# A change to a kernel

A Trainium2 kernel in Tile for eight cores. Each change is traced through the code before it is run; then its result is given, and at the end why.

## The reference

~~~python
import numpy as np
import jax
import jax.numpy as jnp
def _softmax(x, axis=-1):
    return jax.nn.softmax(x, axis=axis)
def _gelu(x):
    return jax.nn.gelu(x, approximate=True)
def _silu(x):
    return jax.nn.silu(x)
def _sigmoid(x):
    return jax.nn.sigmoid(x)
def _layernorm(x, axis=-1, eps=1e-05):
    m = jnp.mean(x, axis=axis, keepdims=True)
    v = jnp.var(x, axis=axis, keepdims=True)
    return (x - m) / jnp.sqrt(v + eps)
def _scatter_add(tgt, idx, src, axis=0):
    return tgt.at[idx].add(src)
def _segment_sum(src, seg, n):
    return jax.ops.segment_sum(src, seg, n)
kernel_name = 'mk_sandwich_d1_jaxref_r4_703b8e'
def setup_float32(seed: int=0):
    np.random.seed(seed)
    _w = jnp.asarray
    def _L0_attn_setup():
        import jax, jax.numpy as jnp
        import numpy as np
        B, L, D_MODEL, D_STATE = (8, 1024, 256, 64)
        key = jax.random.key(0)
        k1, k2, k3, k4 = jax.random.split(key, 4)
        u = jax.random.normal(k1, (B, L, D_MODEL), dtype=jnp.float32)
        A_log = jnp.log(jnp.arange(1, D_STATE + 1, dtype=jnp.float32))
        D = jax.random.normal(k2, (D_MODEL,), dtype=jnp.float32)
        C_re = jax.random.normal(k3, (D_MODEL, D_STATE), dtype=jnp.float32)
        C_im = jax.random.normal(k4, (D_MODEL, D_STATE), dtype=jnp.float32)
        log_dt = jnp.log(jnp.full((D_MODEL,), 0.01, dtype=jnp.float32))
        return {'u': u, 'A_log': A_log, 'D': D, 'C_re': C_re, 'C_im': C_im, 'log_dt': log_dt}
    _L0_attn_in = _L0_attn_setup()
    def _L0_ffn_setup():
        import jax, jax.numpy as jnp
        import numpy as np
        E = 8
        K = 2
        DIM = 256
        DFF = 512
        def _moe(x, Wg, bg, w1, w2):
            B, S, D = x.shape
            t = x.reshape(-1, D)
            logits = t @ Wg.T + bg
            probs = jax.nn.softmax(logits, axis=-1)
            topw, topi = jax.lax.top_k(probs, K)
            topw = topw / jnp.sum(topw, axis=-1, keepdims=True)
            combine = jnp.sum(jax.nn.one_hot(topi, E, dtype=t.dtype) * topw[..., None], axis=1)
            def body(acc, packed):
                w1e, w2e, ce = packed
                h = t @ w1e.T
                gate, up = jnp.split(h, 2, axis=-1)
                a = jax.nn.silu(gate) * up
                o = a @ w2e.T
                return (acc + ce[:, None] * o, None)
            out, _ = jax.lax.scan(body, jnp.zeros_like(t), (w1, w2, combine.T))
            return out.reshape(B, S, D)
        key = jax.random.key(0)
        ks = jax.random.split(key, 5)
        B, S = (4, 512)
        x = jax.random.normal(ks[0], (B, S, DIM), dtype=jnp.float32)
        Wg = jax.random.normal(ks[1], (E, DIM), dtype=jnp.float32) * 0.02
        bg = jax.random.normal(ks[2], (E,), dtype=jnp.float32) * 0.02
        w1 = jax.random.normal(ks[3], (E, DFF, DIM), dtype=jnp.float32) * 0.02
        w2 = jax.random.normal(ks[4], (E, DIM, DFF // 2), dtype=jnp.float32) * 0.02
        return {'x': x, 'Wg': Wg, 'bg': bg, 'w1': w1, 'w2': w2}
    _L0_ffn_in = _L0_ffn_setup()
    _d = {'L0_attn_u': _L0_attn_in['u'], 'L0_attn_A_log': _L0_attn_in['A_log'], 'L0_attn_D': _L0_attn_in['D'], 'L0_attn_C_re': _L0_attn_in['C_re'], 'L0_attn_C_im': _L0_attn_in['C_im'], 'L0_attn_log_dt': _L0_attn_in['log_dt'], 'L0_ffn_Wg': _L0_ffn_in['Wg'], 'L0_ffn_bg': _L0_ffn_in['bg'], 'L0_ffn_w1': _L0_ffn_in['w1'], 'L0_ffn_w2': _L0_ffn_in['w2']}
    _x0 = _d['L0_attn_u']
    _d['L0_attn_u'] = jax.random.normal(jax.random.fold_in(jax.random.key(0), 1), (8, 2048, 256), dtype=_x0.dtype)
    del _x0
    return _d
def reference_float32(L0_attn_u, L0_attn_A_log, L0_attn_D, L0_attn_C_re, L0_attn_C_im, L0_attn_log_dt, L0_ffn_Wg, L0_ffn_bg, L0_ffn_w1, L0_ffn_w2):
    def _L0_attn_ref(u, A_log, D, C_re, C_im, log_dt):
        import jax, jax.numpy as jnp
        import numpy as np
        B, L, D_MODEL, D_STATE = (8, 1024, 256, 64)
        L_ = u.shape[1]
        dt = jnp.exp(log_dt)
        A = -jnp.exp(A_log)
        t = jnp.arange(L_, dtype=u.dtype)
        at = dt[:, None, None] * A[None, None, :] * t[None, :, None]
        K = jnp.einsum('mn,mln->ml', C_re, jnp.exp(at))
        u_f = jnp.fft.rfft(u.transpose(0, 2, 1), n=2 * L_)
        k_f = jnp.fft.rfft(K, n=2 * L_)
        y = jnp.fft.irfft(u_f * k_f, n=2 * L_)[..., :L_]
        return y.transpose(0, 2, 1) + u * D
    def _L0_ffn_ref(x, Wg, bg, w1, w2):
        import jax, jax.numpy as jnp
        import numpy as np
        E = 8
        K = 2
        DIM = 256
        DFF = 512
        def _moe(x, Wg, bg, w1, w2):
            B, S, D = x.shape
            t = x.reshape(-1, D)
            logits = t @ Wg.T + bg
            probs = jax.nn.softmax(logits, axis=-1)
            topw, topi = jax.lax.top_k(probs, K)
            topw = topw / jnp.sum(topw, axis=-1, keepdims=True)
            combine = jnp.sum(jax.nn.one_hot(topi, E, dtype=t.dtype) * topw[..., None], axis=1)
            def body(acc, packed):
                w1e, w2e, ce = packed
                h = t @ w1e.T
                gate, up = jnp.split(h, 2, axis=-1)
                a = jax.nn.silu(gate) * up
                o = a @ w2e.T
                return (acc + ce[:, None] * o, None)
            out, _ = jax.lax.scan(body, jnp.zeros_like(t), (w1, w2, combine.T))
            return out.reshape(B, S, D)
        return _moe(x, Wg, bg, w1, w2)
    x = L0_attn_u
    x = x + _layernorm(_L0_attn_ref(_layernorm(x, axis=-1), L0_attn_A_log, L0_attn_D, L0_attn_C_re, L0_attn_C_im, L0_attn_log_dt), axis=-1)
    x = x + _layernorm(_L0_ffn_ref(_layernorm(x, axis=-1), L0_ffn_Wg, L0_ffn_bg, L0_ffn_w1, L0_ffn_w2), axis=-1)
    return x
_drawn_inputs = setup_float32
def setup_float32(seed=0):
    import zlib
    import numpy as np
    out = dict(_drawn_inputs(seed))
    spreads = {'L0_attn_log_dt': (-4.605170249938965, 0.2)}
    factors = {}
    for name, (base, spread) in spreads.items():
        noise = np.random.default_rng([zlib.crc32(name.encode()), seed]).standard_normal(out[name].shape)
        drawn = base * np.exp(spread * noise) if base else spread * noise
        out[name] = jnp.asarray(drawn.astype(out[name].dtype))
    for name, factor in factors.items():
        out[name] = (out[name] * factor).astype(out[name].dtype)
    return out
def setup_inputs():
    return {k: jnp.asarray(v).astype(jnp.bfloat16) for k, v in setup_float32(0).items()}
def reference(**inputs):
    out = reference_float32(**{k: v.astype(jnp.float32) for k, v in inputs.items()})
    return jax.tree.map(lambda v: v.astype(jnp.bfloat16), out)
~~~

## The kernel

This version passes the check below.

~~~python
import numpy as np
import concourse.bass as bass
import concourse.tile as tile
from concourse import mybir
F32 = mybir.dt.float32
F16 = mybir.dt.float16
BF16 = mybir.dt.bfloat16
ALU = mybir.AluOpType
ACTF = mybir.ActivationFunctionType
AX = mybir.AxisListType
PSUM = bass.MemoryType.PSUM
DRAM = bass.MemoryType.DRAM
GROUPS = [list(range(8))]
P = 128
NCH = 16
MC = 32
NS = 64
EPS = 1e-5
def input_shard_spec():
    ax = ("core_a", "core_b", "hbm")
    return {
        "L0_attn_u": (ax, None, None),
        "L0_attn_D": (ax,),
        "L0_attn_C_re": (ax, None),
        "L0_attn_log_dt": (ax,),
        "L0_ffn_w1": (ax, None, None),
        "L0_ffn_w2": (ax, None, None),
    }
def kernel(tc, ins, outs):
    nc = tc.nc
    out = outs[0]
    u = ins["L0_attn_u"]
    V, S, G, T = nc.vector, nc.scalar, nc.gpsimd, nc.tensor
    from contextlib import ExitStack
    with ExitStack() as es:
        cp = es.enter_context(tc.tile_pool(name="const", bufs=1))
        big = es.enter_context(tc.tile_pool(name="big", bufs=1))
        sm = es.enter_context(tc.tile_pool(name="small", bufs=3))
        wk = es.enter_context(tc.tile_pool(name="work", bufs=3))
        cvs = ExitStack()
        cv = cvs.enter_context(tc.tile_pool(name="conv", bufs=1))
        CW = 128 + 255 + 129 + 1 + 128 + 256
        cst = np.zeros((P, CW), np.float16)
        cst[:, 0:128] = np.eye(P)
        cst[np.arange(P), 128 + 127 - np.arange(P)] = 1.0
        cst[:, 383:512] = np.arange(129)[None, :]
        cst[:, 512] = -(127.0 - np.arange(P))
        cst[0, 513] = 1.0
        cst[0, 641 : 641 + 64] = 1.0
        cst[0, 641 + 128 + 64 : 641 + 256] = 1.0
        cst_t = nc.inline_tensor(cst, name="c_all")
        c16 = cp.tile([P, CW], F16, name="c16")
        xt = big.tile([P, NCH, 256], BF16, name="xt")
        prow = cp.tile([1, 128], BF16, name="prow")
        cd = cp.tile([MC, 2, NS], BF16, name="cd")
        S.dma_start(out=prow[:, 0:64], in_=ins["L0_attn_A_log"][:].rearrange("(o m) -> o m", o=1))
        S.dma_start(out=prow[:, 64:96], in_=ins["L0_attn_log_dt"][:].rearrange("(o m) -> o m", o=1))
        nc.sync.dma_start(out=xt[:, 0:4, :], in_=u[0, 0:512, :].rearrange("(c p) d -> p c d", p=P))
        G.dma_start(out=c16[:], in_=cst_t[:, :])
        S.dma_start(
            out=cd[:], in_=ins["L0_attn_C_re"][:, :].unsqueeze(1).to_broadcast([MC, 2, NS])
        )
        S.dma_start(out=prow[:, 96:128], in_=ins["L0_attn_D"][:].rearrange("(o m) -> o m", o=1))
        for g in range(1, 4):
            nc.sync.dma_start(
                out=xt[:, 4 * g : 4 * g + 4, :],
                in_=u[0, 512 * g : 512 * (g + 1), :].rearrange("(c p) d -> p c d", p=P),
            )
        w1n = cp.tile([P, 4, 256], BF16, name="w1n")
        nc.sync.dma_start(out=w1n[:], in_=ins["L0_ffn_w1"][0].rearrange("(b p) d -> p b d", p=P))
        w2n = cp.tile([P, 2, 256], BF16, name="w2n")
        nc.sync.dma_start(out=w2n[:], in_=ins["L0_ffn_w2"][0].rearrange("(b p) k -> p b k", p=P))
        wgn = cp.tile([8, 256], BF16, name="wgn")
        nc.sync.dma_start(out=wgn[:], in_=ins["L0_ffn_Wg"][:, :])
        bgb = cp.tile([P, 8], BF16, name="bgb")
        nc.sync.dma_start(out=bgb[:], in_=ins["L0_ffn_bg"][:].partition_broadcast(P))
        S.preload_act_table_set("natural_log_exp_and_others")
        idh = c16[:, 0:128]
        jbig = c16[:, 128:383]
        iota = c16[:, 383:512]
        row0 = c16[0:1, 513:641]
        half = [c16[0:1, 641:769], c16[0:1, 769:897]]
        eps_t = cp.tile([P, 1], F32, name="eps_t")
        V.memset(eps_t[:], EPS)
        ones = cp.tile([1, P], BF16, name="ones")
        V.memset(ones[:], 1.0)
        E1 = cv.tile([P, 16, 2, P], F16, name="E1")
        Gz = cv.tile([P, 16, 2, P], F16, name="Gz")
        AQ = cv.tile([P, 16, 8, 16], F32, name="AQ")
        aq = cv.tile([P, 16], F32, name="aq")
        um = cv.tile([P, 8, 17, MC], F16, name="um")
        T0 = cv.tile([P, MC, P], F16, name="T0")
        cnz = cv.tile([P, 16, 2], F16, name="cnz")
        V.memset(um[:, :, 0, :], 0.0)
        V.memset(E1[:, :, 0, 64:128], 0.0)
        V.memset(E1[:, :, 1, 0:64], 0.0)
        V.memset(Gz[64:128, :, 0, :], 0.0)
        V.memset(Gz[0:64, :, 1, :], 0.0)
        V.memset(AQ[:, :, :, 0:1], 0.0)
        V.memset(cnz[:], 0.0)
        def ln_consts(stats, n, want_nmr=True):
            sme = sm.tile([P, n], F32, name="sme")
            V.tensor_tensor(sme[:], stats[:, :, 1], stats[:, :, 4], op=ALU.add)
            dme = sm.tile([P, n], F32, name="dme")
            V.tensor_tensor(dme[:], stats[:, :, 1], stats[:, :, 4], op=ALU.subtract)
            vs = sm.tile([P, n], F32, name="vs")
            V.tensor_tensor(vs[:], stats[:, :, 2], stats[:, :, 5], op=ALU.add)
            d2 = sm.tile([P, n], F32, name="d2")
            V.scalar_tensor_tensor(d2[:], dme[:], 0.25, dme[:], op0=ALU.mult, op1=ALU.mult)
            var = sm.tile([P, n], F32, name="var")
            V.scalar_tensor_tensor(var[:], vs[:], 1.0 / 256, d2[:], op0=ALU.mult, op1=ALU.add)
            return sme, var
        def rstd_act(var, n):
            lv = sm.tile([P, n], F32, name="lv")
            S.activation(lv[:], var[:], ACTF.Ln, bias=eps_t[:])
            rs = sm.tile([P, n], F32, name="rs")
            S.activation(rs[:], lv[:], ACTF.Exp, scale=-0.5)
            return rs
        MAGIC = float(0x5F3759DF)
        def rstd_dve(var, n):
            v = sm.tile([P, n], F32, name="nv")
            V.tensor_scalar(v[:], var[:], EPS, None, op0=ALU.add)
            y = sm.tile([P, n], F32, name="ny")
            V.tensor_scalar(
                y[:].bitcast(mybir.dt.int32), v[:].bitcast(mybir.dt.int32), -0.5, MAGIC, op0=ALU.mult, op1=ALU.add
            )
            for _ in range(3):
                a = sm.tile([P, n], F32, name="na")
                V.scalar_tensor_tensor(a[:], y[:], -0.5, y[:], op0=ALU.mult, op1=ALU.mult)
                b = sm.tile([P, n], F32, name="nb")
                V.tensor_tensor(b[:], a[:], v[:], op=ALU.mult)
                y2 = sm.tile([P, n], F32, name="ny")
                V.scalar_tensor_tensor(y2[:], b[:], 1.5, y[:], op0=ALU.add, op1=ALU.mult)
                y = y2
            return y
        def neg_mean_rstd(sme, rs, n):
            nm = sm.tile([P, n], F32, name="nm%d" % n)
            V.scalar_tensor_tensor(nm[:], sme[:], -0.5, rs[:], op0=ALU.mult, op1=ALU.mult)
            return nm
        ENG = mybir.EngineType
        ms = tc.manual_schedule(engines={ENG.PE, ENG.Activation, ENG.DVE})
        ms.__enter__()
        kp = cvs.enter_context(tc.tile_pool(name="kprep", bufs=1))
        kps_ = ExitStack()
        kpp = kps_.enter_context(tc.tile_pool(name="kps", bufs=1, space=PSUM))
        tpp = kps_.enter_context(tc.tile_pool(name="tpp", bufs=3, space=PSUM))
        pp = kpp.tile([P, 160], F32, name="pp")
        T.matmul(pp[:, 0:96], ones[:], prow[:, 0:96], start=True, stop=True)
        T.matmul(pp[0:64, 96:97], prow[:, 0:64], ones[:, 0:1], start=True, stop=True)
        T.matmul(pp[64:128, 96:97], prow[:, 0:64], ones[:, 0:1], start=True, stop=True)
        for h in range(2):
            T.matmul(
                pp[:, 97:113], half[h], prow[:, 64:96].rearrange("p (q h) -> p h q", h=2)[:, h, :],
                start=(h == 0), stop=(h == 1),
            )
        ep = kp.tile([P, 113], F32, name="ep")
        S.activation(ep[:], pp[:, 0:113], ACTF.Exp)
        lamb, dtb, lamc, dtp = ep[:, 0:64], ep[:, 64:96], ep[:, 96:97], ep[:, 97:113]
        neg = kp.tile([P, 1], F32, name="neg")
        G.tensor_copy(neg[:], c16[:, 512:513])
        idb = cp.tile([P, P], BF16, name="idb")
        G.tensor_copy(idb[:], idh)
        cwp = kpp.tile([P, MC + 16], BF16, name="cwp")
        ctp = cwp[:, 0:MC]
        T.transpose(ctp, cd[:].rearrange("m h n -> m (h n)"), idb[0:MC, 0:MC])
        nld = kp.tile([P, 16], F32, name="nld")
        Z = kp.tile([P, 16, 129], F32, name="Z")
        W = kp.tile([P, 16, 2, NS], F32, name="W")
        xs = cv.tile([P, 8, NCH, MC], F16, name="xs")
        wall = big.tile([P, 8, 1536], BF16, name="wall")
        wsrc = big.tile([P, 1536], BF16, name="wsrc")
        wps = kpp.tile([P, 12, P], BF16, name="wps")
        EX = kp.tile([P, 16, 129], F16, name="EX")
        kth = kp.tile([P, MC], F16, name="kth")
        wgT = cp.tile([P, 2, 8], F16, name="wgT")
        wgp = cwp[:, MC:].rearrange("p (h e) -> p h e", h=2)
        rs_, nm_, sv = {}, {}, {}
        def ln1_stats(g):
            st = sm.tile([P, 4, 6], F32, name="st1")
            for k in range(4):
                V.bn_stats(st[:, k, :], xt[:, 4 * g + k, :])
            sv[g] = ln_consts(st, 4)
        def ln1_rstd(g):
            rs_[g] = rstd_act(sv[g][1], 4)
        def ln1_nm(g):
            nm_[g] = neg_mean_rstd(sv[g][0], rs_[g], 4)
        def ln1_norm(g, k, eng):
            c = 4 * g + k
            dst = xs[:, :, c, :]
            src = xt[:, c, :].rearrange("p (s m) -> p s m", s=8)
            if eng == 0:
                V.tensor_scalar(dst, src, rs_[g][:, k : k + 1], nm_[g][:, k : k + 1], op0=ALU.mult, op1=ALU.add)
            else:
                S.activation(dst, src, ACTF.Identity, scale=rs_[g][:, k : k + 1], bias=nm_[g][:, k : k + 1])
        ln1_stats(0)
        ln1_rstd(0)
        V.tensor_scalar(nld[:], dtp, lamc, -1.0, op0=ALU.mult, op1=ALU.mult)
        G.tensor_tensor(
            Z[:],
            nld[:].unsqueeze(2).to_broadcast([P, 16, 129]),
            iota.unsqueeze(1).to_broadcast([P, 16, 129]),
            op=ALU.mult,
        )
        S.activation(aq[:], nld[:], ACTF.Exp, scale=128.0)
        ctv = ctp.rearrange("p (q h) -> p q h", h=2)
        V.tensor_copy(cnz[0:64, :, 0], ctv[0:64, :, 0])
        V.tensor_copy(cnz[64:128, :, 1], ctv[64:128, :, 1])
        ln1_stats(1)
        ln1_rstd(1)
        ln1_nm(0)
        ln1_norm(0, 0, 0)
        ln1_norm(0, 1, 0)
        ln1_norm(0, 2, 1)
        ln1_norm(0, 3, 1)
        G.tensor_tensor(
            W[:].rearrange("p q h n -> p (q h) n"),
            dtb.unsqueeze(2).to_broadcast([P, MC, NS]),
            lamb.unsqueeze(1).to_broadcast([P, MC, NS]),
            op=ALU.mult,
        )
        for h in range(2):
            for b in range(4):
                T.transpose(wps[:, 4 * h + b, :], w1n[:, b, 128 * h : 128 * h + 128], idb[:])
        for kb in range(2):
            for b in range(2):
                T.transpose(wps[:, 8 + 2 * kb + b, :], w2n[:, b, 128 * kb : 128 * kb + 128], idb[:])
        for h in range(2):
            T.transpose(wgp[:, h, :], wgn[:, 128 * h : 128 * h + 128], idb[0:8, 0:8])
        ln1_stats(2)
        ln1_rstd(2)
        ln1_nm(1)
        ln1_norm(1, 0, 0)
        ln1_norm(1, 1, 0)
        ln1_norm(1, 2, 1)
        ln1_norm(1, 3, 1)
        S.activation(EX[:, 0:8, :], Z[:, 0:8, :], ACTF.Exp)
        ln1_stats(3)
        ln1_rstd(3)
        ln1_nm(2)
        ln1_norm(2, 0, 0)
        ln1_norm(2, 1, 0)
        ln1_norm(2, 2, 0)
        ln1_norm(2, 3, 1)
        S.activation(EX[:, 8:16, :], Z[:, 8:16, :], ACTF.Exp)
        ln1_nm(3)
        ln1_norm(3, 0, 0)
        ln1_norm(3, 1, 0)
        ln1_norm(3, 2, 0)
        ln1_norm(3, 3, 1)
        kps = pp[:, 128:160]
        T.matmul(kps, row0, prow[:, 96:128], start=True, stop=False)
        for q in range(16):
            T.matmul(kps[:, 2 * q : 2 * q + 2], EX[:, q, 0:128], cnz[:, q, :], start=False, stop=(q == 15))
        V.tensor_copy(kth[:], kps)
        V.tensor_copy(wgT[:], wgp)
        S.activation(wsrc[:], wps[:].rearrange("p a b -> p (a b)"), ACTF.Copy)
        S.activation(E1[:, :, 0, 0:64], W[:, :, 0, :], ACTF.Exp, scale=neg[:])
        S.activation(E1[:, :, 1, 64:128], W[:, :, 1, :], ACTF.Exp, scale=neg[:])
        with tc.collective(replica_groups=GROUPS, shared_outs=[um[:], wall[:]], sems=2) as cx:
            i1 = cx.remote_dma_broadcast_einops(
                um[:, :, 1:17, :], xs[:], remote_sem=cx.sems[0], rearrange="R p S c m -> S p R c m"
            )
            i2 = cx.remote_dma_broadcast_einops(
                wall[:], wsrc[:], remote_sem=cx.sems[1], repeat="R p f -> S p R f"
            )
            cx.wait_inc(cx.sems[0], i1, acquire=[um[:]])
            cx.wait_inc(cx.sems[1], i2, acquire=[wall[:]])
        for q in range(16):
            G.tensor_copy(AQ[:, q, :, 1:16], aq[:, q : q + 1].unsqueeze(2).to_broadcast([P, 8, 15]))
        G.tensor_tensor(
            Gz[64:128, :, 1, :], EX[64:128, :, 1:129], cnz[64:128, :, 1:2].to_broadcast([64, 16, P]), op=ALU.mult
        )
        for ib in range(8):
            tps0 = tpp.tile([P, 16, MC], F32, name="tps0")
            for ii in range(16):
                i = 16 * ib + ii
                T.matmul(tps0[:, ii, :], jbig[:, 127 - i : 255 - i], kth[:], start=True, stop=True)
            dst = T0[:, :, 16 * ib : 16 * ib + 16].rearrange("p m i -> p i m")
            if ib % 2 == 0:
                V.tensor_copy(dst, tps0[:])
            else:
                S.activation(dst, tps0[:], ACTF.Copy)
            if ib == 4:
                V.tensor_tensor(
                    Gz[0:64, :, 0, :], EX[0:64, :, 1:129], cnz[0:64, :, 0:1].to_broadcast([64, 16, P]), op=ALU.mult
                )
        kps_.close()
        ys = cv.tile([P, 2, 8, 8, MC], F16, name="ys")
        yr = big.tile([P, 2, 8, 8, MC], F16, name="yr")
        with tc.tile_pool(name="vps", bufs=2, space=PSUM) as vpp, tc.tile_pool(name="yps", bufs=5, space=PSUM) as ypp:
            vt, yt, xt_ = {}, {}, {}
            def conv_v(g):
                vt[g] = vpp.tile([P, 4, P], F32, name="vp")
                for k in range(4):
                    q = 4 * g + k
                    for h in range(2):
                        T.matmul(
                            vt[g][:, k, :], E1[:, q, h, :], um[:, :, 0:16, 2 * q + h], start=(h == 0), stop=(h == 1)
                        )
            def conv_scan(g):
                sx = xt_[g] = wk.tile([P, 4, P], F16, name="sx")
                V.tensor_tensor_scan(
                    sx[:].rearrange("p k t -> p (k t)"),
                    AQ[:, 4 * g : 4 * g + 4].rearrange("p k b c -> p (k b c)"),
                    vt[g][:].rearrange("p k t -> p (k t)"),
                    0.0,
                    op0=ALU.mult,
                    op1=ALU.add,
                )
            def conv_y(g):
                for j in range(2):
                    yp = ypp.tile([P, 4, P], F32, name="yp")
                    for kk in range(4):
                        q, h = 4 * g + 2 * j + kk // 2, kk % 2
                        T.matmul(yp[:, kk, :], T0[:, 2 * q + h, :], um[:, :, 1:17, 2 * q + h], start=True, stop=False)
                        T.matmul(yp[:, kk, :], Gz[:, q, h, :], xt_[g][:, q - 4 * g, :], start=False, stop=True)
                    m0 = 8 * g + 4 * j
                    for cf in range(2):
                        dst = ys[:, cf, :, :, m0 : m0 + 4].rearrange("p b c m -> p m b c")
                        ysrc = yp[:].rearrange("p m (b f c) -> p m b f c", b=8, f=2)[:, :, :, cf, :]
                        if j == 0 or g < 2 or cf == 0:
                            S.activation(dst, ysrc, ACTF.Copy)
                        else:
                            V.tensor_copy(dst, ysrc)
            conv_v(0)
            conv_scan(0)
            conv_v(1)
            conv_scan(1)
            conv_y(0)
            conv_v(2)
            conv_scan(2)
            conv_y(1)
            conv_v(3)
            conv_scan(3)
            conv_y(2)
            conv_y(3)
            with tc.collective(replica_groups=GROUPS, shared_outs=[yr[:]], sems=2) as cx:
                inc = [
                    cx.remote_dma_broadcast_einops(
                        yr[:, pc], ys[:, pc], remote_sem=cx.sems[pc], rearrange="R p S c m -> S p R c m"
                    )
                    for pc in range(2)
                ]
                for pc in range(2):
                    cx.wait_inc(cx.sems[pc], inc[pc], acquire=[yr[:, pc]])
        cvs.close()
        late = es.enter_context(tc.tile_pool(name="late", bufs=1))
        t1 = late.tile([P, NCH, 256], F32, name="t1")
        xT = late.tile([P, 2, 2048], F16, name="xT")
        mine = late.tile([P, NCH, 256], BF16, name="mine")
        cres = cp.tile([P, NCH], F32, name="cres")
        ce = cp.tile([P, NCH, 8], F32, name="ce")
        mh = cp.tile([P, 16], F32, name="mh")
        G.memset(mh[:], -0.5)
        rk = cp.tile([P, 8], F32, name="rk")
        V.tensor_scalar(rk[:], iota[:, 0:8], -1.0, 8.0, op0=ALU.mult, op1=ALU.add)
        ms.__exit__(None, None, None)
        evp = es.enter_context(tc.tile_pool(name="evp", bufs=2))
        hps = es.enter_context(tc.tile_pool(name="hps", bufs=2, space=PSUM))
        ops_ = es.enter_context(tc.tile_pool(name="ops", bufs=2, space=PSUM))
        tps = es.enter_context(tc.tile_pool(name="tps", bufs=1, space=PSUM))
        def stats_(src, n, fast=False):
            st = sm.tile([P, n, 6], F32, name="st%d" % n)
            for k in range(n):
                V.bn_stats(st[:, k, :], src(k))
                yield
            dme = sm.tile([P, n], F32, name="dme%d" % n)
            V.tensor_tensor(dme[:], st[:, :, 1], st[:, :, 4], op=ALU.subtract)
            vs = sm.tile([P, n], F32, name="vs%d" % n)
            V.scalar_tensor_tensor(vs[:], st[:, :, 2], 256.0 * EPS, st[:, :, 5], op0=ALU.add, op1=ALU.add)
            sme = sm.tile([P, n], F32, name="sme%d" % n)
            V.tensor_tensor(sme[:], st[:, :, 1], st[:, :, 4], op=ALU.add)
            yield
            d2 = sm.tile([P, n], F32, name="d2%d" % n)
            V.scalar_tensor_tensor(d2[:], dme[:], 0.25, dme[:], op0=ALU.mult, op1=ALU.mult)
            yield
            var = sm.tile([P, n], F32, name="var%d" % n)
            V.scalar_tensor_tensor(var[:], vs[:], 1.0 / 256, d2[:], op0=ALU.mult, op1=ALU.add)
            rs = sm.tile([P, n], F32, name="rs%d" % n)
            G.tensor_tensor(rs[:], var[:], mh[:, 0:n], op=ALU.pow)
            for _ in range(0 if fast else 4):
                yield
            return sme, rs
        busy = []
        def stage(c0, n, fast):
            fh = c0 // 8
            sme, rs = yield from stats_(lambda k: yr[:, fh, :, (c0 + k) % 8, :], n, fast)
            for k in range(n):
                c = c0 + k
                V.scalar_tensor_tensor(
                    t1[:, c, :].rearrange("p (r m) -> p r m", r=8),
                    yr[:, fh, :, c % 8, :],
                    rs[:, k : k + 1],
                    xt[:, c, :].rearrange("p (r m) -> p r m", r=8),
                    op0=ALU.mult,
                    op1=ALU.add,
                )
                yield
            V.scalar_tensor_tensor(cres[:, c0 : c0 + n], sme[:], -0.5, rs[:], op0=ALU.mult, op1=ALU.mult)
            sme, rs = yield from stats_(lambda k: t1[:, c0 + k, :], n, fast)
            nm = neg_mean_rstd(sme, rs, n)
            yield
            xn = wk.tile([P, 4, 256], F16, name="xn")
            for k in range(n):
                if fast and k % 2:
                    V.tensor_scalar(
                        xn[:, k, :], t1[:, c0 + k, :], rs[:, k : k + 1], nm[:, k : k + 1], op0=ALU.mult, op1=ALU.add
                    )
                else:
                    S.activation(
                        xn[:, k, :], t1[:, c0 + k, :], ACTF.Identity, scale=rs[:, k : k + 1], bias=nm[:, k : k + 1]
                    )
                yield
            for _ in range(3):
                yield
            while busy:
                yield
            busy.append(c0)
            tp = tps.tile([P, 2, 512], F16, name="tp")
            for k in range(n):
                for h in range(2):
                    T.transpose(tp[:, h, 128 * k : 128 * k + 128], xn[:, k, 128 * h : 128 * h + 128], idh)
            for _ in range(3):
                yield
            for h in range(2):
                dst = xT[:, h, 128 * c0 : 128 * (c0 + n)]
                if fast and h:
                    V.tensor_copy(dst, tp[:, h, 0 : 128 * n])
                else:
                    S.activation(dst, tp[:, h, 0 : 128 * n], ACTF.Copy)
                yield
            for _ in range(2):
                yield
            lg = tps.tile([P, 4, 8], F32, name="lg")
            for k in range(n):
                for h in range(2):
                    T.matmul(
                        lg[:, k, :], xT[:, h, 128 * (c0 + k) : 128 * (c0 + k) + 128], wgT[:, h, :],
                        start=(h == 0), stop=(h == 1),
                    )
            for _ in range(3):
                yield
            sh = [P, n, 8]
            l1 = sm.tile(sh, F32, name="l1_%d" % n)
            V.tensor_tensor(l1[:], lg[:, 0:n, :], bgb[:].unsqueeze(1).to_broadcast(sh), op=ALU.add)
            busy.pop()
            yield
            sel, mx = [], []
            for r in range(2):
                m = sm.tile([P, n], F32, name="m%d_%d" % (r, n))
                V.tensor_reduce(m[:], l1[:], axis=AX.X, op=ALU.max)
                yield
                eq = sm.tile(sh, F32, name="eq%d_%d" % (r, n))
                V.tensor_tensor(eq[:], l1[:], m[:].unsqueeze(2).to_broadcast(sh), op=ALU.is_equal)
                yield
                V.tensor_tensor(eq[:], eq[:], rk[:].unsqueeze(1).to_broadcast(sh), op=ALU.mult)
                yield
                fm = sm.tile([P, n], F32, name="fm%d_%d" % (r, n))
                V.tensor_reduce(fm[:], eq[:], axis=AX.X, op=ALU.max)
                yield
                V.tensor_tensor(eq[:], eq[:], fm[:].unsqueeze(2).to_broadcast(sh), op=ALU.is_equal)
                yield
                sel.append(eq)
                mx.append(m)
                if r == 0:
                    l2 = sm.tile(sh, F32, name="l2_%d" % n)
                    V.scalar_tensor_tensor(l2[:], eq[:], -1e30, l1[:], op0=ALU.mult, op1=ALU.add)
                    l1 = l2
                    yield
            df = sm.tile([P, n], F32, name="df_%d" % n)
            V.tensor_tensor(df[:], mx[0][:], mx[1][:], op=ALU.subtract)
            yield
            th = sm.tile([P, n], F32, name="th_%d" % n)
            S.activation(th[:], df[:], ACTF.Tanh, scale=0.5)
            yield
            yield
            dif = sm.tile(sh, F32, name="dif_%d" % n)
            V.tensor_tensor(dif[:], sel[0][:], sel[1][:], op=ALU.subtract)
            sumv = sm.tile(sh, F32, name="sumv_%d" % n)
            V.tensor_tensor(sumv[:], sel[0][:], sel[1][:], op=ALU.add)
            yield
            V.tensor_tensor(dif[:], dif[:], th[:].unsqueeze(2).to_broadcast(sh), op=ALU.mult)
            yield
            V.tensor_tensor(dif[:], dif[:], sumv[:], op=ALU.add)
            yield
            V.tensor_scalar(ce[:, c0 : c0 + n, :], dif[:], 0.5, None, op0=ALU.mult)
            yield
        def finish(c0, n, acc, last):
            sme, rs = yield from stats_(lambda k: acc[:, k, :], n, last)
            nm = neg_mean_rstd(sme, rs, n)
            bb = sm.tile([P, n], F32, name="bb%d" % n)
            V.tensor_tensor(bb[:], nm[:], cres[:, c0 : c0 + n], op=ALU.add)
            yield
            for k in range(n):
                ob = wk.tile([P, 256], F32, name="ob")
                S.activation(ob[:], acc[:, k, :], ACTF.Identity, scale=rs[:, k : k + 1], bias=bb[:, k : k + 1])
                (V if last else G).tensor_tensor(mine[:, c0 + k, :], ob[:], t1[:, c0 + k, :], op=ALU.add)
                yield
            every = evp.tile([P, 8, n, 256], BF16, name="every%d" % n)
            with tc.collective(replica_groups=GROUPS, shared_outs=[every[:]], sems=1) as cx:
                i1 = cx.remote_dma_broadcast_einops(
                    every[:], mine[:, c0 : c0 + n, :], remote_sem=cx.sems[0], repeat="R p c d -> S p R c d"
                )
                cx.wait_inc(cx.sems[0], i1, acquire=[every[:]])
            nb = 8 if n > 1 else 4
            for k in range(n):
                for b in range(0, 8, nb):
                    nc.sync.dma_start(
                        out=out[b : b + nb, 128 * (c0 + k) : 128 * (c0 + k + 1), :].rearrange("b p d -> p b d"),
                        in_=every[:, b : b + nb, k, :],
                    )
            yield
        side = []
        def pull(n):
            for _ in range(n):
                for w in side[:2]:
                    if next(w, 0) == 0:
                        side.remove(w)
        def drain(w):
            while w in side:
                pull(1)
            for _ in w:
                pass
        accs, at = {}, {}
        def w1_step(grp, e):
            c0, n = grp
            nt = 128 * n
            xg = xT[:, :, 128 * c0 : 128 * c0 + nt]
            w1e = wall[:, e, 0:1024].rearrange("p (h f) -> p h f", h=2)
            a = at[(grp, e)] = wk.tile([P, 2, 512], F16, name="a")
            nb = 1 if n == 4 else 2
            for b0 in range(0, 2, nb):
                gp = hps.tile([P, 512], F32, name="gp")
                up = hps.tile([P, 512], F32, name="up")
                for o, dst in ((0, gp), (256, up)):
                    for b in range(b0, b0 + nb):
                        for h in range(2):
                            T.matmul(
                                dst[:, nt * (b - b0) : nt * (b - b0) + nt],
                                w1e[:, h, o + 128 * b : o + 128 * b + 128], xg[:, h, :],
                                start=(h == 0), stop=(h == 1),
                            )
                sg = wk.tile([P, 512], F16, name="sg")
                S.activation(sg[:, 0 : nb * nt], gp[:, 0 : nb * nt], ACTF.Silu)
                V.tensor_tensor(
                    a[:, b0 : b0 + nb, 0:nt],
                    sg[:, 0 : nb * nt].rearrange("p (b t) -> p b t", b=nb),
                    up[:, 0 : nb * nt].rearrange("p (b t) -> p b t", b=nb),
                    op=ALU.mult,
                )
                pull(1)
        def w2_step(grp, e):
            c0, n = grp
            w2e = wall[:, e, 1024:1536].rearrange("p (k d) -> p k d", k=2)
            a = at.pop((grp, e))
            if e == 0:
                accs[grp] = wk.tile([P, n, 256], F32, name="acc%d" % n)
            acc = accs[grp]
            for k0 in range(0, n, 2):
                op = ops_.tile([P, 2, 256], F32, name="op")
                for k in range(k0, min(k0 + 2, n)):
                    for kb in range(2):
                        T.matmul(
                            op[:, k - k0, :], a[:, kb, 128 * k : 128 * k + 128], w2e[:, kb, :],
                            start=(kb == 0), stop=(kb == 1),
                        )
                for k in range(k0, min(k0 + 2, n)):
                    cs = ce[:, c0 + k, e : e + 1]
                    src = op[:, k - k0, :]
                    if k % 2 == 1:
                        if e == 0:
                            S.activation(acc[:, k, :], src, ACTF.Copy, scale=cs)
                        else:
                            oc = wk.tile([P, 256], F32, name="oc")
                            S.activation(oc[:], src, ACTF.Copy, scale=cs)
                            G.tensor_tensor(acc[:, k, :], acc[:, k, :], oc[:], op=ALU.add)
                    elif e == 0:
                        V.tensor_scalar(acc[:, k, :], src, cs, None, op0=ALU.mult)
                    else:
                        V.scalar_tensor_tensor(acc[:, k, :], src, cs, acc[:, k, :], op0=ALU.mult, op1=ALU.add)
                    pull(1)
        groups = [(0, 4), (4, 4), (8, 4), (12, 2), (14, 1), (15, 1)]
        stages = {grp: stage(*grp, i == 0) for i, grp in enumerate(groups)}
        drain(stages[groups[0]])
        side.extend(stages[grp] for grp in groups[1:])
        prev = None
        def second(grp, e):
            w2_step(grp, e)
            if e == 7:
                side.insert(0, finish(*grp, accs.pop(grp), grp == groups[-1]))
        for grp in groups:
            drain(stages[grp])
            for e in range(8):
                w1_step(grp, e)
                if prev is not None:
                    second(*prev)
                prev = (grp, e)
        second(*prev)
        while side:
            drain(side[0])
~~~

## The check

Each version is built for the chip and then run in the instruction-level simulator with its race detector on. The run must end, and the outputs must be finite and agree with the reference within bounds. A version can fail by a data race, a semaphore race, a deadlock, NaN or inf, wrong values, a read of memory that it has not written, or a refusal by the build. The simulator fills memory that was never written with NaN and refuses most reads of bytes that still belong to an earlier tile. Tile gives a tile its slot at its first write; tiles of one tag take their slots in the order in which the code first writes them, while other ready work may be reordered; a deadlock over slots is found when the kernel is built. The race detector takes semaphore waits and drains, with what follows from them, as order. Queue order serves between TensorE's matmuls and transposes, except in the row-tile case below; on another engine it does not order a compute instruction's write after an earlier compute instruction's read, whatever the distance. It also counts as data races, when nothing orders them, two engines on one PSUM bank and 32-partition quadrant, reads included; two matmuls from different row tiles of one tiling mode into one bank and quadrant; and two Pool instructions in which different Q7 cores both read or both write the same 16 partitions, the cores being counted from each operand's start partition. A wait on an engine's compute instruction covers its earlier compute instructions. Most reads of SBUF or PSUM bytes last written under another tensor's name are refused, padding included.

## Change 1, to the kernel above

~~~diff
--- before.py
+++ after.py
@@ -579,7 +579,7 @@
                     else:
                         V.scalar_tensor_tensor(acc[:, k, :], src, cs, acc[:, k, :], op0=ALU.mult, op1=ALU.add)
                     pull(1)
-        groups = [(0, 4), (4, 4), (8, 4), (12, 2), (14, 1), (15, 1)]
+        groups = [(0, 2), (2, 4), (6, 4), (10, 4), (14, 2)]
         stages = {grp: stage(*grp, i == 0) for i, grp in enumerate(groups)}
         drain(stages[groups[0]])
         side.extend(stages[grp] for grp in groups[1:])
~~~

### Trace

1. The diff has one hunk, the `groups` list. Six groups (4, 4, 4, 2, 1, 1 chunks) become five: (0,2), (2,4), (6,4), (10,4), (14,2). It alters `c0` and `n` in `stage`, `finish`, `w1_step` and `w2_step`; the n-suffixed tags (`st4`, `rs2`, `every4`, `acc2` and so on); and the slices of `yr`, `t1`, `xT`, `cres`, `ce`, `mine` and `out`. No n=1 tag remains.

2. Coverage. The chunks are 0-1, 2-5, 6-9, 10-13, 14-15: all 16, once each. Writes to `t1`, `xT`, `ce`, `cres`, `mine` and the rows of `out` leave no hole and do not overlap. No unwritten read arises here.

3. Space. n=1 tags vanish, among them `every1` at 8·1·256·2 = 4096 B per slot, two slots. n=4 and n=2 tags keep their sizes and existed already, so SBUF shrinks. PSUM: `gp` and `up` at two slots take 4 banks, `op` 2, `tp` and `lg` one each: 8, as before.

4. Shapes for n=2. In `w1_step` nt = 256 and nb = 2, so the loop over b0 runs once and fills `gp` with 2·256 = 512 fp32, exactly one bank. In `w2_step`, k0 = 0 only, with k = 0 and 1. For n=4, nt = 512 and nb = 1, again 512 columns. `tp[:, h, 0 : 128 * n]` is 256 or 512 wide. `finish` for (14,2) takes nb = 8 and one store per chunk. All fit.

5. Can the generators stick? `drain(stages[groups[0]])` runs (0,2) alone with `busy` empty, and its `busy.pop()` follows the read of `lg`. Later two members of `side` advance together; one may spin at `while busy:` while the other holds it. If an inserted `finish` displaces the holder, that finish runs out and leaves `side[:2]`. The finish of n=4 has roughly 17 yields, against 48 pulls in an n=4 group or 24 in the n=2 last group, so finishes do not pile up.

6. Slots of n=4 tags in `sm`, bufs=3: at most two stages and one finish have such a tile open together, so three live `rs4` tiles, for instance. Program order supplies their readers before another is needed. `every4` has three uses on two slots, the same count as with the old list. `tp` and `lg` are kept apart by `busy`. No cycle appears.

7. Do the indices into `yr` still hold? The stage has `fh = c0 // 8`, then `yr[:, fh, :, (c0 + k) % 8, :]` for the statistics and `yr[:, fh, :, c % 8, :]` for the residual. `fh` is fixed once per group, so every group must lie within one half of eight chunks.
   - (0,2): fh = 0, c%8 = 0, 1. Right.
   - (2,4): fh = 0, indices 2 to 5. Right.
   - (6,4): fh = 0, and c = 6, 7, 8, 9 gives 6, 7, 0, 1. For c = 8 the read is `yr[:, 0, :, 0, :]`, where chunk 8 needs half 1.
   - (10,4): fh = 1, indices 2 to 5. Right.
   - (14,2): fh = 1, indices 6, 7. Right.
   The old list had a boundary exactly at 8.

8. Does the layout really put chunk 8 in half 1? `conv_y` views the result as `"p m (b f c) -> ..."` with b=8, f=2 and takes `[:, :, :, cf, :]`, so the chunk number is 8·cf + c. `ys[:, cf]` therefore holds chunks 8·cf to 8·cf+7, and `remote_dma_broadcast_einops(yr[:, pc], ys[:, pc], ...)` carries each half to the same half. So `yr[:, 0, :, 0, :]` is chunk 0 and `yr[:, 0, :, 1, :]` is chunk 1.

9. The consequence. For c = 8 and 9 the addition pairs `xt[:, c, :]`, the right residual, with the normalised convolution output of chunks 0 and 1. Sequence rows 1024 to 1279 of every batch get a layernormed term, of order one, from other tokens; `t1`, the routing and the expert results follow. Both halves were written and acquired by `cx.wait_inc(cx.sems[pc], inc[pc], acquire=[yr[:, pc]])`, so the read is finite, in bounds and ordered: nothing but the numbers is off.

10. Remaining places: `cres[:, c0 : c0 + n]`, `ce[:, c0 + k, ...]` and `xT` use absolute chunk numbers, with no half split. `finish` reads `t1[:, c0 + k, :]`, also absolute.

11. Weighing: build, slots, banks and ordering show no fault in the printed lines. The one fault is certain on every schedule: two of sixteen chunks take the wrong half of `yr`, an order-one error in an eighth of the output. The forecast is finite values that differ from the reference.

Verdict before the run: it gives wrong values (chance of passing: 2 in 100).

### Result

The version gave wrong values.

~~~text
AssertionError: relative error 3.945524e-01 > 2e-2
assert 0.39455242558210163 < 0.02
~~~

## Trying a fix

Step 7 found it: group (6, 4) keeps fh = 0 for chunks 8 and 9. Two wrong chunks of sixteen give a relative error near sqrt(1/8) = 0.35 times an order-one factor, which fits the message's 0.3945 against its bound 0.02. The half must follow each chunk.

~~~diff
--- before.py
+++ after.py
@@ -384,11 +384,10 @@
         busy = []
         def stage(c0, n, fast):
-            fh = c0 // 8
-            sme, rs = yield from stats_(lambda k: yr[:, fh, :, (c0 + k) % 8, :], n, fast)
+            sme, rs = yield from stats_(lambda k: yr[:, (c0 + k) // 8, :, (c0 + k) % 8, :], n, fast)
             for k in range(n):
                 c = c0 + k
                 V.scalar_tensor_tensor(
                     t1[:, c, :].rearrange("p (r m) -> p r m", r=8),
-                    yr[:, fh, :, c % 8, :],
+                    yr[:, c // 8, :, c % 8, :],
                     rs[:, k : k + 1],
                     xt[:, c, :].rearrange("p (r m) -> p r m", r=8),
~~~

Statistics and the normalised term now both read half 1, indices 0 and 1, for chunks 8 and 9; every other chunk reads what it read before. No tile, slot or instruction count changes. Reads of half 1 by group (6, 4) wait for its own acquired count. The failing version already built and ran to the comparison, so a second fault would have to be numerical, and the other indices are absolute. Chance of passing: 95 in 100.

The patched version passed the check.

The pass confirms that the two per-chunk half indices cure the fault, though the patched version was not run on a chip. The five-group list stays whole and nothing of the change is given up. Both edits were tested together, not each alone. The pass does not establish the error estimate of 0.35 times an order-one factor, which rests on how the check forms its error.

## Why change 1 failed

The rule comes from the code: `conv_y`'s view `(b f c)` with f=2 puts chunk 8·cf + c at `[:, cf, :, c]`, so a half index computed once per group is right only if no group crosses chunk 8. The six-group list had a boundary there, and that alone protected these lines. A chip would compute the same wrong rows in the failing version, since the addresses are fixed by the code.

The trace in hindsight. The forecast was right, and steps 7 to 9 decided it.

Step 5 counts the pulls rightly. In an n=4 group each expert gives 2 pulls in `w1_step` and 4 in `w2_step`, hence 48 over eight experts, and "24 in the n=2 last group" is 8·(1+2) = 24.

Steps 5 and 6 on generators and slots were partly estimates. The failing version reached the comparison, so neither a build deadlock nor a space refusal occurred in it, and the patched version passed with the same groups.

To carry over. When a list of work groups is changed, check each group against every index computed once from its first element, here `c0 // 8` beside a per-element `% 8`: a group that crosses the boundary reads the wrong half without any report but the numbers.
